# A change to a kernel

A Trainium2 kernel in raw Bass. Each change is traced through the code before it is run; then its result is given, and at the end why.

## The inputs

From the reference program:

~~~python
kernel_name = 'mk_gnn_resnorm_d2_gnn_r8_6d0a05'
~~~

The reference program's inputs, by name, type and shape:

~~~text
x: float32 [50000, 16]
src: int32 [850000]
dst: int32 [850000]
edge_type_6: int32 [850000]
edge_type_8: int32 [850000]
L0_gnn_W: float32 [5, 8, 8]
L0_gnn_Bv: float32 [5, 8]
L1_gnn_W1: float32 [8, 16, 16]
L1_gnn_root1: float32 [16, 16]
L1_gnn_b1: float32 [16]
L1_gnn_W2: float32 [8, 16, 16]
L1_gnn_root2: float32 [16, 16]
L1_gnn_b2: float32 [16]
~~~

## The kernel

This version passes the check below. Parts that the changes do not touch are left out, as marked.

~~~python
import concourse.bass as bass
from concourse import mybir
from contextlib import ExitStack
F32 = mybir.dt.float32
BF16 = mybir.dt.bfloat16
U16 = mybir.dt.uint16
I16 = mybir.dt.int16
I32 = mybir.dt.int32
ALU = mybir.AluOpType
ACT = mybir.ActivationFunctionType
AX = mybir.AxisListType
P = 128
FEAT = 16
NODES1 = 50000
EDGES = 850000
CH = 8
NODES0 = NODES1 // CH
ROW0 = CH * FEAT
TYPES0 = 5
RELS = 8
EPS = 1e-5
TILES = 6656
LISTS = P
PER = TILES // LISTS
COLS = PER * P
LAST_VALID = EDGES - (LISTS - 1) * COLS
FULL_TILES = EDGES // P
WINS = -(-NODES1 // P)
STEPS = 7040
SPAN_BITS = 6
SPAN = 1 << SPAN_BITS
SPANS = STEPS // SPAN
GROUP = 8
GROUPS = STEPS // GROUP
RING = 13
RTILES = RING * SPAN
TURNS = TILES // RTILES
HOLD = -(-(WINS - 1 + SPAN - 1) // SPAN)
ACC_WINS = 400
WINS0 = -(-NODES0 // P)
TAIL0 = NODES0 - (WINS0 - 1) * P
SPAN0 = 32
RING0 = 4
RTILES0 = RING0 * SPAN0
BLOCKS0 = TILES // SPAN0
PER_ROUND = 8
TILE_ROUNDS = BLOCKS0 // PER_ROUND
ROUNDS = -(-(FULL_TILES + WINS0) // (SPAN0 * PER_ROUND))
GATES = 220
PARTS = 4
TPW = 7
SETS = WINS0 // TPW
CHUNK = TPW * CH
assert TILES == TURNS * RTILES and TILES * P >= EDGES and STEPS >= FULL_TILES + WINS
assert STEPS - (WINS - 1) <= TILES and ACC_WINS >= WINS - 1 + GROUP and WINS0 == SETS * TPW
assert ROUNDS * PER_ROUND <= GATES and HOLD + 1 < RING and RING0 >= 3
class Steps:
    def __init__(self, eng, sem, done=0):
        self.eng, self.sem, self.n, self.done = eng, sem, 0, done
    def __call__(self, ins):
        ins.then_inc(self.sem, 1)
        self.n += 1
    def wait(self):
        self.eng.wait_ge(self.sem, self.done + self.n)
class Scope:
    def __init__(self, nc, ctx, prefix):
        self.nc, self.ctx, self.prefix = nc, ctx, prefix
        self.sems = []
        ctx.callback(self.clear)
    def clear(self):
        if self.sems:
            self.nc.clear_and_free_semaphores(self.sems)
            self.nc.all_engine_barrier()
    def sb(self, name, shape, dt=F32):
        return self.ctx.enter_context(self.nc.sbuf_tensor(f"{self.prefix}_{name}", shape, dt))
    def ps(self, name, shape):
        return self.ctx.enter_context(self.nc.psum_tensor(f"{self.prefix}_{name}", shape, F32))
    def sem(self, name):
        self.sems.append(self.nc.alloc_semaphore(name=f"{self.prefix}_{name}"))
        return self.sems[-1]
    def block(self):
        return self.ctx.enter_context(self.nc.Block())
def fetch(pool, out, table, idx, count, landed):
    for j in range(count):
        pool.indirect_dma_start(out=out[:, j, :], out_offset=None, in_=table,
                                in_offset=bass.IndirectOffsetOnAxis(ap=idx[:, j:j + 1], axis=0)).then_inc(landed, 16)
def load_x(eng, env, x_sb, landed):
    eng.dma_start(x_sb[:, 0:WINS0 - 1, :], env.x[0:(WINS0 - 1) * P * CH, :]
                  .rearrange("(t n o) b -> n t (o b)", n=P, o=CH)).then_inc(landed, 16)
    eng.dma_start(x_sb[0:TAIL0, WINS0 - 1, :], env.x[(WINS0 - 1) * P * CH:NODES1, :]
                  .rearrange("(n o) b -> n (o b)", o=CH)).then_inc(landed, 16)
LIST_PARTS = ((0, 112), (112, 127))
def load_list(eng, to, frm, landed):
    for a, z in LIST_PARTS:
        eng.dma_start(to[a:z, :], frm[a * COLS:z * COLS].rearrange("(p c) -> p c", c=COLS)).then_inc(landed, 16)
    eng.dma_start(to[LISTS - 1:LISTS, 0:LAST_VALID],
                  frm[(LISTS - 1) * COLS:EDGES].rearrange("(p c) -> p c", p=1)).then_inc(landed, 16)
def stage_edges(nc, env):
    width = TYPES0 * ROW0
    with ExitStack() as ctx:
        s = Scope(nc, ctx, "ed")
        src = s.sb("src", [P, COLS], I32)
        typ6 = s.sb("typ6", [P, COLS], I32)
        typ8 = s.sb("typ8", [P, COLS], I32)
        flat = s.sb("flat", [P, COLS])
        x_sb = s.sb("x_sb", [P, WINS0, ROW0])
# ... lines 107 to 135 left out
        got = s.sb("got", [P, SPAN // PARTS, P], I32)
        pad = s.sb("pad", [16, (TILES * P - EDGES) // 16], I32)
        turn_ps = [s.ps(f"turn_ps{b}", [P, 512]) for b in range(2)]
        mul_ps = s.ps("mul_ps", [P, 2, 512])
        bend_ps = s.ps("bend_ps", [P, 512])
        wide_ps = [s.ps(f"wide_ps{b}", [P, 4, P]) for b in range(2)]
        small_in, x_in, last_in, src_in, type6_in, type8_in, dst_stored, padded, iotas = map(s.sem, (
            "small_in", "x_in", "last_in", "src_in", "type6_in", "type8_in", "dst_stored", "padded", "iotas"))
        mix_ready, staged, turned, back, multiplied, read_out, step = map(s.sem, (
            "mix_ready", "staged", "turned", "back", "multiplied", "read_out", "step"))
        below_ready, bend_ready, steps_ready, tables_ready, tables_out, tables_back = map(s.sem, (
            "below_ready", "bend_ready", "steps_ready", "tables_ready", "tables_out", "tables_back"))
        got_in, got_ready, got_turned, got_used = [s.sem(f"got_in{b}") for b in range(PARTS)], s.sem("got_ready"), s.sem(
            "got_turned"), s.sem("got_used")
        idx0_ready, idx1_ready, wide_turned, wide_read, idx_out = map(s.sem, (
            "idx0_ready", "idx1_ready", "wide_turned", "wide_read", "idx_out"))
        stored = [s.sem(f"stored{b}") for b in range(2)]
        block = s.block()
        table0 = env.table0.rearrange("(n r) f -> n (r f)", n=NODES0)
        batches = PER // 4
        half, part = SPAN // 2, SPAN // PARTS
        @block.sync
        def _(sp):
            sp.wait_ge(padded, 1)
            strided = env.dst[0:FULL_TILES * P].rearrange("(t q) -> t q", q=P)[:, P - 1:P]
            for a, z in LIST_PARTS:
                sp.dma_start(last_i[a:z, :], strided[a * PER:z * PER, :].rearrange("(p k) q -> p (k q)", k=PER)
                             ).then_inc(last_in, 16)
            left = FULL_TILES - (LISTS - 1) * PER
            sp.dma_start(last_i[LISTS - 1:LISTS, 0:left], strided[(LISTS - 1) * PER:, :].rearrange(
                "(p k) q -> p (k q)", k=left)).then_inc(last_in, 16)
            sp.wait_ge(padded, 2)
            load_x(sp, env, x_sb, x_in)
            sp.dma_start(env.dst_d[0:EDGES].rearrange("(a b) -> a b", a=2000),
                         env.dst.rearrange("(a b) -> a b", a=2000)).then_inc(dst_stored, 16)
            sp.dma_start(env.dst_d[EDGES:].rearrange("(a b) -> a b", a=16), pad[:, :]).then_inc(dst_stored, 16)
            sp.dma_start(env.gate_t[0:1, 0:BLOCKS0], env.dst[0:(BLOCKS0 - 1) * SPAN0 * P + 1]
                         [0::SPAN0 * P].rearrange("(a k) -> a k", a=1)).then_inc(dst_stored, 16)
            sp.wait_ge(padded, 5)
            load_list(sp, src, env.src, src_in)
            load_list(sp, typ6, env.type6, type6_in)
            load_list(sp, typ8, env.type8, type8_in)
            for t in range(WINS0):
                rows = TAIL0 if t == WINS0 - 1 else P
                sp.wait_ge(read_out, t + 1)
                sp.dma_start(table0[t * P:t * P + rows, :], out[0:rows, t % 2, :]).then_inc(stored[t % 2], 16)
            sp.wait_ge(tables_ready, 1)
            for to, frm in ((env.step_d, step_v), (env.step0_d, step_v0)):
                sp.dma_start(to.rearrange("(p j) -> p j", j=SPAN), frm[0:SPANS, :]).then_inc(tables_out, 16)
            for to, frm in ((env.first_d, first_w), (env.first0_d, first_w0)):
                sp.dma_start(to.rearrange("(p j) -> p j", j=SPAN // GROUP), frm[0:SPANS, :]).then_inc(tables_out, 16)
            sp.dma_start(env.gate_d.rearrange("(p j) -> p j", j=2), gate_w[0:SPANS, :]).then_inc(tables_out, 16)
            sp.dma_start(env.need_d.rearrange("(p j) -> p j", j=1), need[0:SPANS, :]).then_inc(tables_out, 16)
            sp.wait_ge(tables_out, 96)
            for to, frm in ((env.steps, env.step_d), (env.steps0, env.step0_d), (env.firsts, env.first_d),
                            (env.firsts0, env.first0_d), (env.gate_w, env.gate_d), (env.needs, env.need_d)):
                sp.dma_start(to[:, :], frm.rearrange("(a k) -> a k", a=1)).then_inc(tables_back, 16)
            sp.wait_ge(wide_read, batches)
            sp.dma_start(env.idx0_d, typ6[:, :]).then_inc(idx_out, 16)
            sp.wait_ge(wide_read, 2 * batches)
            sp.dma_start(env.idx1_d, typ8[:, :]).then_inc(idx_out, 16)
            sp.wait_ge(idx_out, 32)
            sp.wait_ge(tables_back, 96)
            sp.wait_ge(dst_stored, 48)
            for b in range(2):
                sp.wait_ge(stored[b], 16 * ((WINS0 + 1 - b) // 2))
        @block.gpsimd
        def _(pool):
            nc.gpsimd.iota(win_id[:, :], pattern=[[1, WINS]], base=0, channel_multiplier=0,
                           allow_small_or_imprecise_dtypes=True).then_inc(iotas, 1)
            nc.gpsimd.iota(step_id[:, :], pattern=[[1, SPAN]], base=0, channel_multiplier=SPAN,
                           allow_small_or_imprecise_dtypes=True).then_inc(iotas, 1)
            nc.gpsimd.iota(env.lane_id[:, :], pattern=[[1, P]], base=0, channel_multiplier=0,
                           allow_small_or_imprecise_dtypes=True).then_inc(iotas, 1)
            nc.gpsimd.iota(env.rel_id[:, :], pattern=[[1, RELS]], base=0, channel_multiplier=0,
                           allow_small_or_imprecise_dtypes=True).then_inc(iotas, 1)
            pool.wait_ge(steps_ready, 1)
            pool.wait_ge(dst_stored, 48)
            rows = env.dst_d.rearrange("(t q) -> t q", q=P)
            for b in range(PARTS):
                if b:
                    pool.wait_ge(got_turned, b * part // 4)
                fetch(pool, got[0:SPANS], rows, step_i[0:SPANS, b * part:(b + 1) * part], part, got_in[b])
        @block.scalar
        def _(act):
            for i in range(CH):
                act.dma_start(rep[i * FEAT:(i + 1) * FEAT, :],
                              env.w0[i:i + 1, :].to_broadcast([FEAT, TYPES0 * CH])).then_inc(small_in, 16)
            act.dma_start(bias_in[:, :], env.b0.rearrange("(a t) o -> a (t o)", a=1)).then_inc(small_in, 16)
            act.dma_start(env.ident[:, :], env.eye).then_inc(small_in, 16)
            act.wait_ge(x_in, 32)
            def stage(t):
                if t > 1:
                    act.wait_ge(turned, t - 1)
                nc.scalar.copy(xt[:, t % 2, :], x_sb[:, t, :]).then_inc(staged, 1)
            stage(0)
            for t in range(WINS0):
                if t + 1 < WINS0:
                    stage(t + 1)
                act.wait_ge(turned, t + 1)
                if t > 1:
                    act.wait_ge(multiplied, t - 1)
                nc.scalar.copy(x_turned[:, t % 2, :], turn_ps[t % 2][:, 0:P]).then_inc(back, 1)
                act.wait_ge(multiplied, t + 1)
                if t > 1:
                    act.wait_ge(stored[t % 2], 16 * (t // 2))
                nc.scalar.copy(out[:, t % 2, 0:512], mul_ps[:, 0, :])
                nc.scalar.copy(out[:, t % 2, 512:width], mul_ps[:, 1, 0:width - 512]).then_inc(read_out, 1)
            def turned_lists(to, done):
                view = to[:, :].rearrange("q (p k) -> q k p", k=PER)
                for n in range(batches):
                    act.wait_ge(wide_turned, done + n + 1)
                    nc.scalar.copy(view[:, 4 * n:4 * n + 4, :], wide_ps[n % 2][:, :, :]).then_inc(wide_read, 1)
            act.wait_ge(idx0_ready, 1)
            turned_lists(typ6, 0)
            by_step = env.local[:, :].rearrange("e (p j) -> e j p", j=SPAN)
            for n in range(SPAN // 4):
                act.wait_ge(got_turned, n + 1)
                nc.scalar.copy(by_step[:, 4 * n:4 * n + 4, :], turn_ps[n % 2][:, :].rearrange(
                    "e (j p) -> e j p", j=4)[:, :, 0:SPANS]).then_inc(got_used, 1)
            act.wait_ge(idx1_ready, 1)
            turned_lists(typ8, batches)
        @block.tensor
        def _(pe):
            pe.wait_ge(small_in, 16 * (CH + 2))
            pe.wait_ge(below_ready, 1)
            nc.tensor.matmul(bend_ps[:, 0:WINS], ones[:, :], below[:, :], start=True, stop=True
                             ).then_inc(bend_ready, 1)
            pe.wait_ge(mix_ready, 1)
            def turn(t):
                pe.wait_ge(staged, t + 1)
                if t > 1:
                    pe.wait_ge(back, t - 1)
                nc.tensor.transpose(turn_ps[t % 2][:, 0:P], xt[:, t % 2, :], env.ident[:, :]).then_inc(turned, 1)
            turn(0)
            for t in range(WINS0):
                if t + 1 < WINS0:
                    turn(t + 1)
                pe.wait_ge(back, t + 1)
                if t:
                    pe.wait_ge(read_out, t)
                for k, (a, z) in enumerate(((0, 512), (512, width))):
                    nc.tensor.matmul(mul_ps[:, k, 0:z - a], x_turned[:, t % 2, :], mix[:, a:z], start=True, stop=False)
                    last = nc.tensor.matmul(mul_ps[:, k, 0:z - a], one_row[:, :], bias_row[:, a:z],
                                            start=False, stop=True)
                last.then_inc(multiplied, 1)
            def turn_lists(ready, done):
                pe.wait_ge(ready, 1)
                for n in range(batches):
                    if done + n > 1:
                        pe.wait_ge(wide_read, done + n - 1)
                    for j in range(4):
                        k = 4 * n + j
                        last = nc.tensor.transpose(wide_ps[n % 2][:, j, :], flat[:, k * P:(k + 1) * P], env.ident[:, :])
                    last.then_inc(wide_turned, 1)
            turn_lists(idx0_ready, 0)
            pe.wait_ge(back, WINS0)
            for n in range(SPAN // 4):
                if n % (part // 4) == 0:
                    pe.wait_ge(got_ready, n // (part // 4) + 1)
                if n > 1:
                    pe.wait_ge(got_used, n - 1)
                for j in range(4):
                    k = (4 * n + j) % part
                    last = nc.tensor.transpose(turn_ps[n % 2][:, j * P:j * P + SPANS],
                                               got[0:SPANS, k, :].bitcast(F32), env.ident[0:SPANS, 0:SPANS])
                last.then_inc(got_turned, 1)
            turn_lists(idx1_ready, batches)
        @block.vector
        def _(dve):
            st = Steps(dve, step)
            nc.vector.memset(last_i[:, :], NODES1).then_inc(padded, 1)
            nc.vector.memset(x_sb[:, WINS0 - 1, :], 0.0)
            nc.vector.memset(pad[:, :], NODES1)
            nc.vector.memset(env.gate_t[:, :], NODES1).then_inc(padded, 1)
            nc.vector.memset(src[:, LAST_VALID:], 0).then_inc(padded, 1)
            nc.vector.memset(typ6[:, LAST_VALID:], 0).then_inc(padded, 1)
            nc.vector.memset(typ8[:, LAST_VALID:], 0).then_inc(padded, 1)
            nc.vector.memset(one_row[:, :], 1.0)
            st(nc.vector.memset(ones[:, :], 1.0))
# ... lines 316 to 322 left out
            for a, z in ((0, 256), (256, WINS)):
# ... lines 324 to 329 left out
                st.wait()
            dve.sem_inc(below_ready, 1)
            dve.wait_ge(small_in, 16 * (CH + 2))
            st(nc.vector.tensor_reduce(lane[:, :], env.ident[:, :].rearrange("p (o b) -> p b o", b=FEAT),
# ... lines 334 to 340 left out
            st.wait()
            dve.sem_inc(mix_ready, 1)
            dve.wait_ge(bend_ready, 1)
            st(nc.vector.tensor_tensor(bend[:, :], bend_ps[:, 0:WINS], win_id[:, :], ALU.add))
            st.wait()
            lasts = WINS - 1
            for b in range(2):
                view = cmp[:, 0:half * lasts].rearrange("p (j w) -> p j w", w=lasts)
                st(nc.vector.tensor_tensor(view, bend[:, 0:lasts].unsqueeze(1).to_broadcast([P, half, lasts]),
                                           step_id[:, b * half:(b + 1) * half].unsqueeze(2)
                                           .to_broadcast([P, half, lasts]), ALU.is_lt))
                st.wait()
                st(nc.vector.tensor_reduce(step_w[:, b * half:(b + 1) * half], view, AX.X, ALU.add))
                st.wait()
            st(nc.vector.tensor_tensor(step_t[:, :], step_id[:, :], step_w[:, :], ALU.subtract))
            st.wait()
            st(nc.vector.tensor_copy(step_i[:, :], step_t[:, :]))
            st.wait()
            dve.sem_inc(steps_ready, 1)
            grouped = step_w[:, :].rearrange("p (g j) -> p g j", j=GROUP)
            st(nc.vector.tensor_tensor(step_c[:, :].rearrange("p (g j) -> p g j", j=GROUP), grouped,
# ... lines 362 to 409 left out
def stage_sum0(nc, env):
    with ExitStack() as ctx:
        s = Scope(nc, ctx, "s0")
        rows = s.sb("rows", [P, RTILES0, ROW0])
        idx = s.sb("idx", [P, RING0, SPAN0], I32)
# ... lines 415 to 418 left out
        start, free, hot_ready, multiplied, added = map(s.sem, ("start", "free", "hot_ready", "multiplied", "added"))
        idx_in = [s.sem(f"idx_in{b}") for b in range(RING0)]
        landed = [s.sem(f"landed{b}") for b in range(RING0)]
# ... lines 422 to 425 left out
            def load(k):
                return eng.value_load(gate[0:1, bass.ds(k, 1)])
# ... lines 428 to 435 left out
        def _(sp):
            def body(b, turn, k):
                sp.wait_ge(free, k + 1)
                sp.dma_start(idx[:, b, :], env.idx0_d[:, bass.ds(k * SPAN0, SPAN0)]).then_inc(idx_in[b], 16)
            each_block(sp, env.gate_t, NODES0, TILE_ROUNDS, body)
        @block.gpsimd
        def _(pool):
            pool.wait_ge(start, 1)
            def body(b, turn, k):
                pool.wait_ge(idx_in[b], (turn + 1) * 16)
                pool.sem_inc(claimed, 1)
                fetch(pool, rows[:, b * SPAN0:(b + 1) * SPAN0], env.table0, idx[:, b], SPAN0, landed[b])
            each_block(pool, env.gate_t, NODES0, TILE_ROUNDS, body)
        @block.tensor
        def _(pe):
            pe.wait_ge(start, 1)
            pe.sem_inc(free, 2)
            def body(b, turn, k):
                with pe.If(pe.value_load(env.gate_t[0:1, bass.ds(k, 1)]) < NODES0):
                    pe.wait_ge(landed[b], (turn + 1) * (16 * SPAN0))
                for g in range(per):
                    _, where = nc.values_load_multi_w_load_instructions(
                        env.steps0[0:1, bass.ds(k * SPAN0 + g * GROUP, GROUP)], engines=[pe.engine],
                        min_val=0, max_val=RTILES0 * GROUP - 1)
                    pe.wait_ge(hot_ready, k * per + g + 1)
                    pe.wait_ge(added, k * per + g + 1)
                    for c in range(2):
                        nc.tensor.matmul(ps[g % 2][:, c * 512:(c + 1) * 512], zero[:, 0:P], zero[:, :],
                                         start=True, stop=False, skip_group_check=True)
                    for j, v in enumerate(where):
                        last = nc.tensor.matmul(ps[g % 2][:, bass.ds((v % GROUP) * ROW0, ROW0)], hot[:, g % 2, j, :],
                                                rows[:, bass.ds(v // GROUP, 1), :].rearrange("e a f -> e (a f)"),
                                                start=False, stop=True, skip_group_check=True)
                    last.then_inc(multiplied, 1)
                pe.sem_inc(free, 1)
            each_block(pe, env.gate_w, WINS0, ROUNDS, body)
        @block.vector
        def _(dve):
            nc.vector.memset(zero[:, :], 0.0)
            nc.vector.memset(env.acc0[:, :, :], 0.0)
            nc.vector.tensor_copy(iota_ps[:, 0:P], env.lane_id[:, :])
            nc.vector.memset(rows[:, :, :], 0.0).then_inc(start, 1)
            dve.wait_ge(start, 1)
            dve.sem_inc(added, 2)
            def body(b, turn, k):
                def add(g):
                    first = dve.value_load(env.firsts0[0:1, bass.ds(k * per + g, 1)], min_val=0, max_val=WINS0)
                    at = env.acc0[:, bass.ds(first, GROUP), :]
                    dve.wait_ge(multiplied, k * per + g + 1)
                    dve.wait_ge(added, k * per + g + 2)
                    nc.vector.tensor_tensor(at, at, ps[g % 2][:, :].rearrange("n (w f) -> n w f", f=ROW0),
                                            ALU.add).then_inc(added, 1)
                for g in range(per):
                    if g > 1:
                        add(g - 2)
                    local = env.local[:, bass.ds(k * SPAN0 + g * GROUP, GROUP)]
                    nc.vector.tensor_tensor(hot[:, g % 2, :, :], iota_ps[:, 0:P].unsqueeze(1).to_broadcast(
                        [P, GROUP, P]), local.unsqueeze(2).to_broadcast([P, GROUP, P]), ALU.is_equal
                        ).then_inc(hot_ready, 1)
                add(per - 2)
                add(per - 1)
            each_block(dve, env.gate_w, WINS0, ROUNDS, body)
# ... lines 498 to 516 left out
class Table:
    def __init__(self, nc, env, s, values, weights, table, root_d, root_sb, by_window):
        self.nc, self.env, self.values = nc, env, values
        self.root_d, self.root_sb, self.by_window = root_d, root_sb, by_window
# ... lines 521 to 536 left out
    def load_weights(self, eng):
        for i in range(CH):
            eng.dma_start(self.rep[i * FEAT:(i + 1) * FEAT, 0:RELS * FEAT].rearrange("b (r c) -> b r c", c=FEAT),
                          self.w.rearrange("r b c -> b r c")).then_inc(self.weights_in, 16)
            eng.dma_start(self.rep[i * FEAT:(i + 1) * FEAT, RELS * FEAT:], self.root).then_inc(self.weights_in, 16)
    def make_mix(self, dve):
        nc, st = self.nc, Steps(dve, self.mix_step)
# ... lines 544 to 555 left out
    def pe(self, pe):
        nc = self.nc
        pe.wait_ge(self.mix_ready, 1)
        def turn(t):
            pe.wait_ge(self.staged, t + 1)
            if t > 1:
                pe.wait_ge(self.back, t - 1)
            nc.tensor.transpose(self.turn_ps[t % 2][:, 0:P], self.xt[:, t % 2, :],
                                self.env.ident[:, :]).then_inc(self.turned, 1)
# ... lines 565 to 579 left out
        def stage(t):
            if t > 1:
                act.wait_ge(self.turned, t - 1)
            nc.scalar.copy(self.xt[:, t % 2, :], self.values[:, t, :]).then_inc(self.staged, 1)
        def turn_back(t):
            act.wait_ge(self.turned, t + 1)
            if t > 1:
                act.wait_ge(self.multiplied, t - 1)
            nc.scalar.copy(self.x_turned[:, t % 2, :], self.turn_ps[t % 2][:, 0:P]).then_inc(self.back, 1)
# ... lines 589 to 600 left out
    def dve(self, dve):
        nc = self.nc
        for t in range(WINS0):
            dve.wait_ge(self.multiplied, t + 1)
            if t > 1:
                dve.wait_ge(self.stored[t % 2], (t // 2) * self.per_tile())
            nc.vector.tensor_copy(self.out[:, t % 2, 512:1024], self.mul_ps[t % 2][:, 1, :])
            to = self.out[:, t % 2, 1024:] if self.root_d is not None else self.root_sb[:, t, :]
            nc.vector.tensor_copy(to, self.mul_ps[t % 2][:, 2, 0:ROW0]).then_inc(self.read_rest, 1)
    def per_tile(self):
        return 16 if self.root_d is None else 32
    def sp(self, sp):
        for t in range(WINS0):
            rows = TAIL0 if t == WINS0 - 1 and not self.by_window else P
            sp.wait_ge(self.read_out, t + 1)
            sp.wait_ge(self.read_rest, t + 1)
            at = slice(t * P * CH, t * P * CH + rows * CH)
            pattern = "(o n) c -> n o c" if self.by_window else "(n o) c -> n o c"
            sp.dma_start(self.flat[at, :].rearrange(pattern, o=CH), self.out[0:rows, t % 2, 0:self.width]
                         .rearrange("n (o c) -> n o c", o=CH)).then_inc(self.stored[t % 2], 16)
            if self.root_d is not None:
                at = slice(t * P * CH, (t + 1) * P * CH)
                sp.dma_start(self.root_d[at, :].rearrange("(n o) c -> n (o c)", o=CH),
                             self.out[:, t % 2, self.width:]).then_inc(self.stored[t % 2], 16)
        for b in range(2):
            sp.wait_ge(self.stored[b], self.per_tile() * ((WINS0 + 1 - b) // 2))
def stage_x1(nc, env, weights, table):
    slots = WINS0 * CH
    with ExitStack() as ctx:
# ... lines 630 to 638 left out
        def _(sp):
            sp.wait_ge(zeroed, 1)
            load_x(sp, env, x_sb, loaded)
            tb.load_weights(sp)
            sp.wait_ge(x1_ready, 1)
            sp.dma_start(env.x1_d.rearrange("(t n o) b -> n t (o b)", n=P, o=CH), x_sb[:, :, :]).then_inc(x1_stored, 16)
            tb.sp(sp)
            sp.wait_ge(x1_stored, 16)
        @block.scalar
        def _(act):
            act.wait_ge(var_ready, 1)
            nc.scalar.activation(var[:, :], var[:, :], ACT.Sqrt).then_inc(rooted, 1)
            tb.act(act)
        @block.tensor
        def _(pe):
            tb.pe(pe)
        @block.vector
        def _(dve):
            st = Steps(dve, step)
            nc.vector.memset(x_sb[:, WINS0 - 1, :], 0.0).then_inc(zeroed, 1)
            tb.make_mix(dve)
            dve.wait_ge(loaded, 32)
            layer0 = env.acc0[:, 0:WINS0, :]
            st(nc.vector.tensor_tensor(x_sb[:, :, :], x_sb[:, :, :], layer0, ALU.add))
            st.wait()
            def root():
                dve.sem_inc(var_ready, 1)
                dve.wait_ge(rooted, 1)
            layer_norm(nc, st, x_sb[:, :, :].rearrange("p t (o b) -> p (t o) b", b=FEAT),
                       layer0.rearrange("p t (o b) -> p (t o) b", b=FEAT), mean[:, :], var[:, :], slots, root)
            dve.sem_inc(x1_ready, 1)
            dve.sem_inc(tb.values_ready, 1)
            tb.dve(dve)
class Norm:
    def __init__(self, nc, env, s, ps):
        self.nc, self.env = nc, env
# ... lines 675 to 683 left out
        small = ps[:, 3584:4096]
        self.ends_ps = small[0:RELS, 0:2 * P].rearrange("r (j p) -> r j p", j=2)
        self.start_ps = small[:, 2 * P:2 * P + 2 * RELS].rearrange("p (j r) -> p j r", j=2)
        self.wide_ps = small[:, 0:2 * P].rearrange("p (j q) -> p j q", j=2)
        self.turn_ps = [ps[:, b * 512:(b + 1) * 512].rearrange("q (k p) -> q k p", k=4) for b in (5, 6)]
        self.before = s.sb("before", [P, 1], I32)
        self.after = s.sb("after", [P, 1], I32)
# ... lines 691 to 694 left out
        self.back_row = s.sb("back_row", [P, P])
        self.ends = s.sb("ends", [P, 2, RELS])
        self.carry_in = s.sb("carry_in", [RELS, 2, P])
        self.carry_row = s.sb("carry_row", [RELS, 2, P])
        self.start_row = s.sb("start_row", [RELS, 2, P])
        self.start = s.sb("start", [P, 2, RELS])
        (self.padded, self.type_in, self.dst_in, self.summed, self.wide_ready, self.wide_turned, self.turned,
         self.rows_ready, self.returned, self.step, self.norm_ready, self.list_turned, self.list_read) = map(s.sem, (
             "padded", "type_in", "dst_in", "summed", "wide_ready", "wide_turned", "turned", "rows_ready", "returned",
             "nstep", "norm_ready", "list_turned", "list_read"))
        self.batches = PER // 4
    def sp(self, sp):
        env = self.env
        sp.wait_ge(self.padded, 1)
        sp.dma_start(self.count[:, :].bitcast(I32), env.dst_d.rearrange("(p c) -> p c", c=COLS)
                     ).then_inc(self.dst_in, 16)
        sp.dma_start(self.before[1:P, :], env.dst_d[0:(P - 1) * COLS].rearrange("(p c) -> p c", c=COLS)
                     [:, COLS - 1:COLS]).then_inc(self.dst_in, 16)
        sp.dma_start(self.after[0:P - 1, :], env.dst_d[COLS:P * COLS].rearrange("(p c) -> p c", c=COLS)
                     [:, 0:1]).then_inc(self.dst_in, 16)
        load_list(sp, self.norm[:, :].bitcast(I32), env.type8, self.type_in)
    def pe(self, pe):
# ... lines 717 to 724 left out
        for j in range(2):
            nc.tensor.transpose(self.start_ps[:, j, :], self.start_row[:, j, :],
                                ident[0:RELS, 0:RELS]).then_inc(self.returned, 1)
        pe.wait_ge(self.norm_ready, 1)
        for n in range(self.batches):
# ... lines 730 to 735 left out
    def act(self, act):
        view = self.env.big0[:, :].rearrange("q (p k) -> q k p", k=PER)
        for n in range(self.batches):
            act.wait_ge(self.list_turned, n + 1)
            self.nc.scalar.copy(view[:, 4 * n:4 * n + 4, :], self.turn_ps[n % 2]).then_inc(self.list_read, 1)
    def dve(self, dve):
        nc, env = self.nc, self.env
        st = Steps(dve, self.step)
        nc.vector.memset(self.before[:, :], -1)
        nc.vector.memset(self.after[:, :], NODES1 + 1)
        nc.vector.memset(self.norm[:, :].bitcast(I32)[:, LAST_VALID:], 0).then_inc(self.padded, 1)
        dst = self.count[:, :].bitcast(I32)
# ... lines 748 to 763 left out
        for seg, col in ((self.in_first, first), (self.in_last, last)):
            st(nc.vector.tensor_scalar(seg, dst, col, -float(2 * RELS), ALU.is_equal, ALU.mult))
        st.wait()
        dve.sem_inc(self.wide_ready, 1)
        dve.wait_ge(self.type_in, 48)
        st(nc.vector.tensor_copy(self.rel, typ))
# ... lines 770 to 772 left out
        st.wait()
        for r in range(RELS):
            for j, seg in enumerate((self.in_first, self.in_last)):
                st(nc.vector.tensor_scalar(self.junk, seg, float(r - 2 * RELS), 0.0, ALU.is_equal, ALU.add,
                                           accum_out=self.ends[:, j, r:r + 1]))
                st.wait()
# ... lines 779 to 784 left out
        st.wait()
        dve.sem_inc(self.summed, 1)
        dve.wait_ge(self.turned, 2)
        cont = self.cont_row[0:RELS, 1:P]
        st(nc.vector.tensor_tensor(self.carry_in[:, 0, 1:P], cont, self.ends_ps[:, 1, 0:P - 1], ALU.mult))
        st(nc.vector.tensor_tensor(self.carry_in[:, 1, 0:P - 1], cont, self.ends_ps[:, 0, 1:P], ALU.mult))
        st.wait()
        st(nc.vector.tensor_tensor_scan(self.carry_row[:, 0, :], self.pass_row[0:RELS, :], self.carry_in[:, 0, :], 0.0,
                                        ALU.mult, ALU.add))
        st(nc.vector.tensor_tensor_scan(self.carry_row[:, 1, ::-1], self.back_row[0:RELS, ::-1],
                                        self.carry_in[:, 1, ::-1], 0.0, ALU.mult, ALU.add))
        st.wait()
        st(nc.vector.tensor_copy(self.start_row[:, 0, :], self.carry_row[:, 0, :]))
        st(nc.vector.tensor_tensor(self.start_row[:, 1, 0:P - 1], self.carry_row[:, 0, 1:P],
                                   self.carry_row[:, 1, 0:P - 1], ALU.add))
        st.wait()
        dve.sem_inc(self.rows_ready, 1)
        dve.wait_ge(self.returned, 2)
        st(nc.vector.tensor_copy(self.start[:, :, :], self.start_ps[:, :, :]))
        st.wait()
        count = self.count
        for r in range(RELS):
            st(nc.vector.tensor_scalar(self.mine, self.rel, float(r), None, ALU.is_equal))
            st.wait()
            st(nc.vector.tensor_tensor_scan(count[:, :], self.keep[:, 0:COLS], self.mine, self.start[:, 0, r:r + 1],
                                            ALU.mult, ALU.add))
            st.wait()
            st(nc.vector.tensor_tensor_scan(count[:, ::-1], self.keep[:, COLS:0:-1], count[:, ::-1],
                                            self.start[:, 1, r:r + 1], ALU.mult, ALU.max))
            st.wait()
            st(nc.vector.copy_predicated(self.norm[:, :], self.mine.bitcast(U16), count[:, :]))
            st.wait()
        st(nc.vector.tensor_scalar_max(self.norm[:, :], self.norm[:, :], 1.0))
        st.wait()
        st(nc.vector.reciprocal(self.norm[:, :], self.norm[:, :]))
        st.wait()
        dve.sem_inc(self.norm_ready, 1)
    def carry_col(self, st, dst, j):
        col = self.start[:, j, 0:1]
        at = 0 if j == 0 else COLS - 1
        st(self.nc.vector.tensor_copy(col, dst[:, at:at + 1]))
        return col
def stage_layer(nc, env, name, table, bias, first_layer):
    with ExitStack() as ctx:
        s = Scope(nc, ctx, name)
        rows = s.sb("rows", [P, RTILES, FEAT])
        idx = s.sb("idx", [P, RING, SPAN], I32)
        hot = s.sb("hot", [P, 2, GROUP, P])
        zero = s.sb("zero", [1, P])
        bias_in = s.sb("bias_in", [P, FEAT])
        ps = s.ps("ps", [P, 8 * 512])
        free, claimed, started, hot_ready, multiplied, added, scaled, root_in, other_in, bias_added = map(
            s.sem, ("free", "claimed", "started", "hot_ready", "multiplied", "added", "scaled",
                    "root_in", "other_in", "bias_added"))
        idx_in = [s.sem(f"idx_in{b}") for b in range(RING)]
        landed = [s.sem(f"landed{b}") for b in range(RING)]
        norm = Norm(nc, env, s, ps) if first_layer else None
        sums = [ps[:, b * 512:b * 512 + GROUP * FEAT] for b in range(2)]
        lane_ps = ps[:, 2 * 512:2 * 512 + P]
        acc, root = env.acc, env.root
        per = SPAN // GROUP
        by_node = lambda d: d.rearrange("(w n) f -> n w f", n=P)
        block = s.block()
        @block.sync
        def _(sp):
            for b in range(RING):
                sp.dma_start(idx[:, b, :], env.idx1_d[:, b * SPAN:(b + 1) * SPAN]).then_inc(idx_in[b], 16)
            if norm:
                norm.sp(sp)
            sp.dma_start(bias_in[:, :], bias.rearrange("(a c) -> a c", a=1).to_broadcast([P, FEAT])
                         ).then_inc(root_in, 16)
            sp.wait_ge(started, 1)
            if first_layer:
                sp.dma_start(root, by_node(env.root1_d)).then_inc(root_in, 16)
            else:
                sp.dma_start(env.x1, by_node(env.x1_d)).then_inc(other_in, 16)
            with sp.Fori(0, TURNS - 1) as i:
                for b in range(RING):
                    sp.wait_ge(landed[b], (i + 1) * (16 * SPAN))
                    sp.dma_start(idx[:, b, :], env.idx1_d[:, bass.ds((i + 1) * RTILES + b * SPAN, SPAN)]
                                 ).then_inc(idx_in[b], 16)
            if not first_layer:
                sp.wait_ge(other_in, 16)
        @block.gpsimd
        def _(pool):
            pool.sem_inc(free, RING)
            with pool.Fori(0, TURNS) as i:
                for b in range(RING):
                    pool.wait_ge(idx_in[b], (i + 1) * 16)
                    pool.wait_ge(free, i * RING + b + 1)
                    pool.sem_inc(claimed, 1)
                    fetch(pool, rows[:, b * SPAN:(b + 1) * SPAN], table, idx[:, b], SPAN, landed[b])
        @block.scalar
        def _(act):
            if norm:
                norm.act(act)
                act.wait_ge(norm.list_read, norm.batches)
            with act.Fori(0, TURNS) as i:
                for b in range(RING):
                    act.wait_ge(landed[b], (i + 1) * (16 * SPAN))
                    for j in range(SPAN):
                        at = rows[:, b * SPAN + j, :]
                        last = nc.scalar.activation(at, at, ACT.Copy,
                                                    scale=env.big0[:, bass.ds((i * RING + b) * SPAN + j, 1)])
                    last.then_inc(scaled, 1)
        @block.tensor
        def _(pe):
            if norm:
                norm.pe(pe)
            pe.wait_ge(started, 1)
            def span(m):
                for g in range(per):
                    _, where = nc.values_load_multi_w_load_instructions(
                        env.steps[0:1, bass.ds(m * SPAN + g * GROUP, GROUP)], engines=[pe.engine],
                        min_val=0, max_val=RTILES * GROUP - 1)
                    pe.wait_ge(hot_ready, m * per + g + 1)
                    pe.wait_ge(added, m * per + g + 1)
                    nc.tensor.matmul(sums[g % 2], zero[:, :], zero[:, :], start=True, stop=False,
                                     skip_group_check=True)
                    for j, v in enumerate(where):
                        last = nc.tensor.matmul(sums[g % 2][:, bass.ds((v % GROUP) * FEAT, FEAT)], hot[:, g % 2, j, :],
                                                rows[:, bass.ds(v // GROUP, 1), :].rearrange("e a f -> e (a f)"),
                                                start=False, stop=True, skip_group_check=True)
                    last.then_inc(multiplied, 1)
            def wait_tiles(m):
                need = pe.value_load(env.needs[0:1, bass.ds(m, 1)], min_val=1, max_val=TURNS * RING)
                pe.wait_ge(scaled, need)
            with pe.Fori(0, HOLD) as m:
                wait_tiles(m)
                span(m)
            with pe.Fori(HOLD, SPANS) as m:
                wait_tiles(m)
                span(m)
                pe.sem_inc(free, 1)
        @block.vector
        def _(dve):
            if norm:
                norm.dve(dve)
                dve.wait_ge(norm.list_read, norm.batches)
            nc.vector.memset(zero[:, :], 0.0)
            nc.vector.memset(acc[:, :, :], 0.0)
            nc.vector.tensor_copy(lane_ps, env.lane_id[:, :]).then_inc(started, 1)
            dve.wait_ge(started, 1)
            dve.sem_inc(added, 2)
            def span(m):
                def add(g):
                    first = dve.value_load(env.firsts[0:1, bass.ds(m * per + g, 1)], min_val=0, max_val=WINS - 1)
                    at = acc[:, bass.ds(first, GROUP), :]
                    dve.wait_ge(multiplied, m * per + g + 1)
                    dve.wait_ge(added, m * per + g + 2)
                    nc.vector.tensor_tensor(at, at, sums[g % 2].rearrange("n (w f) -> n w f", f=FEAT), ALU.add
                                            ).then_inc(added, 1)
                for g in range(per):
                    if g > 1:
                        add(g - 2)
                    local = env.local[:, bass.ds(m * SPAN + g * GROUP, GROUP)]
                    nc.vector.tensor_tensor(hot[:, g % 2, :, :], lane_ps.unsqueeze(1).to_broadcast([P, GROUP, P]),
                                            local.unsqueeze(2).to_broadcast([P, GROUP, P]), ALU.is_equal
                                            ).then_inc(hot_ready, 1)
                add(per - 2)
                add(per - 1)
            with dve.Fori(0, SPANS) as m:
                span(m)
            dve.wait_ge(root_in, 32 if first_layer else 16)
            nc.vector.tensor_tensor(root, root, bias_in[:, :].unsqueeze(1).to_broadcast([P, CH * WINS0, FEAT]),
                                    ALU.add).then_inc(bias_added, 1)
            dve.wait_ge(bias_added, 1)
            dve.wait_ge(added, GROUPS + 2)
            nodes = acc[:, 0:CH * WINS0, :]
            nc.vector.tensor_tensor(nodes, nodes, root, ALU.add).then_inc(bias_added, 1)
            dve.wait_ge(bias_added, 2)
            if first_layer:
                nc.vector.tensor_scalar(nodes, nodes, 0.0, None, ALU.max).then_inc(bias_added, 1)
                dve.wait_ge(bias_added, 3)
def stage_middle(nc, env, weights, table):
    with ExitStack() as ctx:
        s = Scope(nc, ctx, "mid")
        values = env.acc[:, 0:CH * WINS0, :].rearrange("n (t o) f -> n t (o f)", o=CH)
        root = env.root.rearrange("n (t o) f -> n t (o f)", o=CH)
        tb = Table(nc, env, s, values, weights, table, None, root, True)
        block = s.block()
        @block.sync
        def _(sp):
            tb.load_weights(sp)
            tb.sp(sp)
        @block.scalar
        def _(act):
            tb.act(act)
        @block.tensor
        def _(pe):
            tb.pe(pe)
        @block.vector
        def _(dve):
            tb.make_mix(dve)
            dve.sem_inc(tb.values_ready, 1)
            tb.dve(dve)
def stage_output(nc, env):
    with ExitStack() as ctx:
        s = Scope(nc, ctx, "end")
        big = s.sb("big", [P, CHUNK, FEAT])
        stat1 = s.sb("stat1", [P, CHUNK])
        stat2 = s.sb("stat2", [P, CHUNK])
        step, asked, answered, finished, stored = map(s.sem, ("step", "asked", "answered", "finished", "stored"))
        block = s.block()
        @block.sync
        def _(sp):
            for c in range(TPW):
                sp.wait_ge(finished, c + 1)
                a, z = c * CHUNK, min((c + 1) * CHUNK, WINS - 1)
                sp.dma_start(env.out[a * P:z * P, :].rearrange("(w n) f -> n w f", n=P), env.acc[:, a:z, :]
                             ).then_inc(stored, 16)
            rest = NODES1 - (WINS - 1) * P
            sp.dma_start(env.out[(WINS - 1) * P:NODES1, :], env.acc[0:rest, WINS - 1, :]).then_inc(stored, 16)
            sp.wait_ge(stored, 16 * (TPW + 1))
        @block.scalar
        def _(act):
            for c in range(TPW):
                here = env.acc[:, c * CHUNK:(c + 1) * CHUNK, :]
                act.wait_ge(asked, c * 3 + 1)
                nc.scalar.activation(big[:, :, :], here, ACT.Exp).then_inc(answered, 1)
                act.wait_ge(asked, c * 3 + 2)
                nc.scalar.activation(stat1[:, :], stat1[:, :], ACT.Ln).then_inc(answered, 1)
                act.wait_ge(asked, c * 3 + 3)
                nc.scalar.activation(stat2[:, :], stat2[:, :], ACT.Sqrt).then_inc(answered, 1)
        @block.vector
        def _(dve):
            st = Steps(dve, step)
            stat = lambda v: v.unsqueeze(2).to_broadcast([P, CHUNK, FEAT])
            for c in range(TPW):
                here = env.acc[:, c * CHUNK:(c + 1) * CHUNK, :]
                x1 = env.x1[:, c * CHUNK:(c + 1) * CHUNK, :]
                def ask(n):
                    dve.sem_inc(asked, 1)
                    dve.wait_ge(answered, c * 3 + n)
                st(nc.vector.tensor_reduce(stat1[:, :], here, AX.X, ALU.max))
                st.wait()
                st(nc.vector.tensor_tensor(here, here, stat(stat1[:, :]), ALU.subtract))
                st.wait()
                ask(1)
                st(nc.vector.tensor_reduce(stat1[:, :], big[:, :, :], AX.X, ALU.add))
                st.wait()
                ask(2)
                st(nc.vector.tensor_tensor(here, here, stat(stat1[:, :]), ALU.subtract))
                st.wait()
                st(nc.vector.tensor_tensor(here, here, x1, ALU.add))
                st.wait()
                layer_norm(nc, st, here, big[:, :, :], stat1[:, :], stat2[:, :], CHUNK, lambda: ask(3))
                dve.sem_inc(finished, 1)
class Env:
    pass
def gnn_layers(nc, x, src, dst, type6, type8, w0, b0, w1, root1, bias1, w2, root2, bias2, eye, out):
    env = Env()
    env.x, env.src, env.dst, env.type6, env.type8, env.eye, env.out = x, src, dst, type6, type8, eye, out
    env.w0, env.b0 = w0, b0
    dram = lambda name, shape, dt=F32: nc.dram_tensor(name, shape, dt, kind="Internal").ap()
    env.dst_d = dram("dst_d", (TILES * P,), I32)
    env.idx0_d = dram("idx0_d", (P, TILES), I32)
    env.idx1_d = dram("idx1_d", (P, TILES), I32)
    env.step_d = dram("step_d", (STEPS,), I16)
    env.step0_d = dram("step0_d", (STEPS,), I16)
    env.first_d = dram("first_d", (GROUPS,), I32)
    env.first0_d = dram("first0_d", (GROUPS,), I32)
    env.gate_d = dram("gate_d", (GATES,), I32)
    env.need_d = dram("need_d", (SPANS,), I32)
    env.table0 = dram("table0", (NODES0 * TYPES0, ROW0))
    nodes = WINS0 * CH * P
    table1 = dram("table1", (NODES1 * RELS, FEAT))
    table2 = dram("table2", (nodes * RELS, FEAT))
    env.root1_d = dram("root1_d", (nodes, FEAT))
    env.x1_d = dram("x1_d", (nodes, FEAT))
    with ExitStack() as ctx:
        ctx.enter_context(nc.allow_non_contiguous_dma(reason="single columns of the edge list; nodes by window"))
        s = Scope(nc, ctx, "all")
        env.ident = s.sb("ident", [P, P])
        env.lane_id = s.sb("lane_id", [P, P])
        env.rel_id = s.sb("rel_id", [P, RELS])
        env.local = s.sb("local", [P, STEPS], BF16)
        env.steps = s.sb("steps", [1, STEPS], I16)
        env.firsts = s.sb("firsts", [1, GROUPS], I32)
        env.needs = s.sb("needs", [1, SPANS], I32)
        with ExitStack() as early:
            e = Scope(nc, early, "early")
            env.steps0 = e.sb("steps0", [1, STEPS], I16)
            env.firsts0 = e.sb("firsts0", [1, GROUPS], I32)
            env.gate_w = e.sb("gate_w", [1, GATES], I32)
            env.gate_t = e.sb("gate_t", [1, GATES], I32)
            stage_edges(nc, env)
            env.acc0 = e.sb("acc0", [P, WINS0 + GROUP, ROW0])
            stage_sum0(nc, env)
            stage_x1(nc, env, (w1, root1), table1)
        env.big0 = s.sb("big0", [P, COLS])
        env.big1 = s.sb("big1", [P, COLS])
        env.big2 = s.sb("big2", [P, COLS])
        env.big3 = s.sb("big3", [P, COLS + 8])
        env.acc = env.big1[:, 0:ACC_WINS * FEAT].rearrange("n (w f) -> n w f", f=FEAT)
        env.root = env.big2[:, 0:CH * WINS0 * FEAT].rearrange("n (w f) -> n w f", f=FEAT)
        env.x1 = env.big3[:, 0:CH * WINS0 * FEAT].rearrange("n (w f) -> n w f", f=FEAT)
# ... lines 1082 to 1085 left out
def kernel(**inputs):
    import numpy as _np
    import concourse.bacc as _bacc
    from concourse import mybir as _mybir
    from concourse.bass_utils import run_bass_kernel_spmd as _run
    nc = _bacc.Bacc("TRN2", target_bir_lowering=False, num_devices=1)
    names = ["x", "src", "dst", "edge_type_6", "edge_type_8", "L0_gnn_W", "L0_gnn_Bv", "L1_gnn_W1",
             "L1_gnn_root1", "L1_gnn_b1", "L1_gnn_W2", "L1_gnn_root2", "L1_gnn_b2", "eye"]
    arrays, args = {}, []
    for name in names:
        a = _np.eye(P, dtype=_np.float32) if name == "eye" else _np.asarray(inputs[name])
        if name == "L0_gnn_W":
            a = a.transpose(2, 0, 1).reshape(CH, TYPES0 * CH)
        a = _np.ascontiguousarray(a)
        arrays[f"in_{name}_dram"] = a
        args.append(nc.dram_tensor(f"in_{name}_dram", a.shape, _mybir.dt.from_np(a.dtype), kind="ExternalInput").ap())
    args.append(nc.dram_tensor("out_0_dram", (NODES1, FEAT), _mybir.dt.float32, kind="ExternalOutput").ap())
# ... lines 1103 to 1106 left out
~~~

## The check

Each version is built for the chip and then run in the instruction-level simulator with its race detector on. The run must end, and the outputs must be finite and agree with the reference within bounds. A version can fail by a data race, a semaphore race, a deadlock, NaN or inf, wrong values, a read of memory that it has not written, or a refusal by the build. The simulator fills memory that was never written with NaN and refuses most reads of bytes that still belong to an earlier tile.

## Change 1, to the kernel above

~~~diff
--- before.py
+++ after.py
@@ -33,6 +33,8 @@
 GROUP = 8
 GROUPS = STEPS // GROUP
 RING = 13
+BY_SP = 1
+BY_POOL = SPAN - BY_SP
 RTILES = RING * SPAN
 TURNS = TILES // RTILES
 HOLD = -(-(WINS - 1 + SPAN - 1) // SPAN)
@@ -193,8 +195,9 @@
             sp.wait_ge(wide_read, batches)
             sp.dma_start(env.idx0_d, typ6[:, :]).then_inc(idx_out, 16)
             sp.wait_ge(wide_read, 2 * batches)
-            sp.dma_start(env.idx1_d, typ8[:, :]).then_inc(idx_out, 16)
-            sp.wait_ge(idx_out, 32)
+            sp.dma_start(env.idx1_d[:, TILES:], typ8[:, 0:RTILES]).then_inc(idx_out, 16)
+            sp.dma_start(env.idx1_d[:, 0:TILES], typ8[:, :]).then_inc(idx_out, 16)
+            sp.wait_ge(idx_out, 48)
             sp.wait_ge(tables_back, 96)
             sp.wait_ge(dst_stored, 48)
             for b in range(2):
@@ -830,6 +833,7 @@
         rows = s.sb("rows", [P, RTILES, FEAT])
         idx = s.sb("idx", [P, RING, SPAN], I32)
         hot = s.sb("hot", [P, 2, GROUP, P])
+        row_idx = s.sb("row_idx", [1, 2, P], I32)
         zero = s.sb("zero", [1, P])
         bias_in = s.sb("bias_in", [P, FEAT])
         ps = s.ps("ps", [P, 8 * 512])
@@ -838,31 +842,64 @@
                     "root_in", "other_in", "bias_added"))
         idx_in = [s.sem(f"idx_in{b}") for b in range(RING)]
         landed = [s.sem(f"landed{b}") for b in range(RING)]
+        rows_in = [s.sem(f"rows_in{b}") for b in range(RING)]
+        row_idx_in, rows_claimed = s.sem("row_idx_in"), s.sem("rows_claimed")
         norm = Norm(nc, env, s, ps) if first_layer else None
         sums = [ps[:, b * 512:b * 512 + GROUP * FEAT] for b in range(2)]
         lane_ps = ps[:, 2 * 512:2 * 512 + P]
         acc, root = env.acc, env.root
         per = SPAN // GROUP
+        table_rows = NODES1 * RELS
         by_node = lambda d: d.rearrange("(w n) f -> n w f", n=P)
         block = s.block()
         @block.sync
         def _(sp):
-            for b in range(RING):
-                sp.dma_start(idx[:, b, :], env.idx1_d[:, b * SPAN:(b + 1) * SPAN]).then_inc(idx_in[b], 16)
+            def load_idx(n, b):
+                at = bass.ds(n * SPAN, SPAN) if not isinstance(n, int) else slice(n * SPAN, (n + 1) * SPAN)
+                sp.dma_start(idx[:, b, :], env.idx1_d[:, at]).then_inc(idx_in[b], 16)
+            def load_row_idx(n, half):
+                at = bass.ds(n * SPAN + BY_POOL, 1) if not isinstance(n, int) else slice(
+                    n * SPAN + BY_POOL, (n + 1) * SPAN)
+                sp.dma_start(row_idx[:, half, :], env.idx1_d[:, at].rearrange("q a -> a q")).then_inc(row_idx_in, 16)
+            def turn(i):
+                for b in range(RING):
+                    n = i * RING + b
+                    half = n % 2 if isinstance(i, int) else bass.ds(n % 2, 1)
+                    sp.wait_ge(row_idx_in, 16 * (n + 1))
+                    load_row_idx(n + 1, (n + 1) % 2 if isinstance(i, int) else bass.ds((n + 1) % 2, 1))
+                    sp.wait_ge(free, n + 1)
+                    sp.sem_inc(rows_claimed, 1)
+                    for c in range(P // 4):
+                        _, where = nc.values_load_multi_w_load_instructions(
+                            row_idx[0:1, half, 4 * c:4 * c + 4], engines=[sp.engine],
+                            min_val=0, max_val=table_rows - 1)
+                        for j, v in enumerate(where):
+                            q = 4 * c + j
+                            sp.dma_start(rows[q:q + 1, b * SPAN + BY_POOL, :], table[bass.ds(v, 1), :]
+                                         ).then_inc(rows_in[b], 16)
+                    if isinstance(i, int) and n == 0:
+                        continue
+                    sp.wait_ge(landed[b - 1], (16 * BY_POOL) * ((i + 1) if b else i))
+                    load_idx(n + RING - 1, (b - 1) % RING)
+            for b in range(RING - 1):
+                load_idx(b, b)
+            load_row_idx(0, 0)
             if norm:
                 norm.sp(sp)
             sp.dma_start(bias_in[:, :], bias.rearrange("(a c) -> a c", a=1).to_broadcast([P, FEAT])
                          ).then_inc(root_in, 16)
+            load_idx(RING - 1, RING - 1)
+            turn(0)
             sp.wait_ge(started, 1)
             if first_layer:
                 sp.dma_start(root, by_node(env.root1_d)).then_inc(root_in, 16)
             else:
                 sp.dma_start(env.x1, by_node(env.x1_d)).then_inc(other_in, 16)
-            with sp.Fori(0, TURNS - 1) as i:
-                for b in range(RING):
-                    sp.wait_ge(landed[b], (i + 1) * (16 * SPAN))
-                    sp.dma_start(idx[:, b, :], env.idx1_d[:, bass.ds((i + 1) * RTILES + b * SPAN, SPAN)]
-                                 ).then_inc(idx_in[b], 16)
+            with sp.Fori(1, TURNS) as i:
+                turn(i)
+            for b in range(RING):
+                sp.wait_ge(idx_in[b], 16 * (TURNS + 1 if b < RING - 1 else TURNS))
+            sp.wait_ge(row_idx_in, 16 * (TURNS * RING + 1))
             if not first_layer:
                 sp.wait_ge(other_in, 16)
         @block.gpsimd
@@ -873,7 +910,7 @@
                     pool.wait_ge(idx_in[b], (i + 1) * 16)
                     pool.wait_ge(free, i * RING + b + 1)
                     pool.sem_inc(claimed, 1)
-                    fetch(pool, rows[:, b * SPAN:(b + 1) * SPAN], table, idx[:, b], SPAN, landed[b])
+                    fetch(pool, rows[:, b * SPAN:(b + 1) * SPAN], table, idx[:, b], BY_POOL, landed[b])
         @block.scalar
         def _(act):
             if norm:
@@ -881,7 +918,8 @@
                 act.wait_ge(norm.list_read, norm.batches)
             with act.Fori(0, TURNS) as i:
                 for b in range(RING):
-                    act.wait_ge(landed[b], (i + 1) * (16 * SPAN))
+                    act.wait_ge(landed[b], (i + 1) * (16 * BY_POOL))
+                    act.wait_ge(rows_in[b], (i + 1) * (16 * BY_SP * P))
                     for j in range(SPAN):
                         at = rows[:, b * SPAN + j, :]
                         last = nc.scalar.activation(at, at, ACT.Copy,
@@ -1039,7 +1077,7 @@
     dram = lambda name, shape, dt=F32: nc.dram_tensor(name, shape, dt, kind="Internal").ap()
     env.dst_d = dram("dst_d", (TILES * P,), I32)
     env.idx0_d = dram("idx0_d", (P, TILES), I32)
-    env.idx1_d = dram("idx1_d", (P, TILES), I32)
+    env.idx1_d = dram("idx1_d", (P, TILES + RTILES), I32)
     env.step_d = dram("step_d", (STEPS,), I16)
     env.step0_d = dram("step0_d", (STEPS,), I16)
     env.first_d = dram("first_d", (GROUPS,), I32)
~~~

### Trace

1. Hunks in order.
 - Constants: `BY_SP = 1`, `BY_POOL = 63`.
 - stage_edges: `idx1_d` is written in two parts, and the wait on `idx_out` goes from 32 to 48.
 - stage_layer: adds `row_idx` [1,2,128] I32, thirteen `rows_in` semaphores, `row_idx_in` and `rows_claimed`.
 - SP: new `load_idx`, `load_row_idx` and `turn`. The idx prefetch moves, and end waits on `idx_in` and `row_idx_in` are added.
 - Pool: `fetch` takes 63 columns instead of 64.
 - ACT: waits on `landed` with 63 and on `rows_in`.
 - `idx1_d` grows to TILES + RTILES columns.

2. Sizes. RTILES = 13·64 = 832, TURNS = 8, SPANS = 110, HOLD = ceil(453/64) = 8. `idx1_d` has 7488 columns. Its columns 0..6655 come from `typ8[:, :]` and 6656..7487 from `typ8[:, 0:RTILES]`, 832 columns each way. Both DMAs follow `sp.wait_ge(wide_read, 2 * batches)`, so all of `typ8` is in place. Three DMAs increment `idx_out` to 48, the value waited for. The largest idx read is n = 103, block 103 + 12 = 115, columns 7360..7423. The largest row read is n = 104, column 104·64 + 63 = 6719. Both are written columns inside the tensor.

3. Does each idx slot hold the right block? The initial loads give block b in slot b for 0..11, and slot 12 after the bias DMA. At step n = 0, `continue` skips the load. At n = 1, `landed[0]` reaches 1008 and `load_idx(13, 0)` runs: block 13 into slot 0. At n = 13 (i = 1, b = 0) the wait is on `landed[-1]`, slot 12, at 1008·1, then block 25 goes into slot 12; 25 mod 13 = 12. At n = 103, `landed[11]` at 1008·8 precedes block 115 into slot 11. The awaited gather has finished with the old indices, so the overwrite is ordered.

4. `idx_in` totals. Slots 0..11 get 1 + 8 = 9 loads; slot 12 gets 1 + 7 = 8. The end waits are 16·9 and 16·8, matching. Pool's wait `(i + 1) * 16` for a slot always precedes the gather whose landing lets SP issue the next load, so at most one load per slot is open. The extra blocks 104..115 are awaited at the end and never gathered.

5. `row_idx`. Step n waits for 16·(n+1), then issues load n+1 into the other half. Only one load on that semaphore is ever in flight, so partial increments cannot mix. Does load n+1 overwrite the half still being read for n−1? The reads of n−1 are SP register loads earlier in the same stream, and every loaded value addresses a row DMA that SP has already issued before reaching load n+1. The loads must have returned for those issues. The final wait is 16·105, and loads are n = 0..104, 105 of them.

6. Contents: `env.idx1_d[:, at].rearrange("q a -> a q")` places lane q's index for column n·64+63 at position q. The row DMA writes `rows[q:q+1, b * SPAN + BY_POOL, :]`, the cell that Pool's `range(63)` no longer fills. The old table index and lane are kept. Each is 16 floats from one table row into one partition; such a plain DMA may start at any partition. Index bound 399999 equals NODES1·8 − 1; padded edges were set to zero in `src` and `typ8`. The lines composing the index are left out.

7. `rows_in` counts: 128 DMAs of 16 give 2048 per turn, and ACT waits `(i + 1) * (16 * 1 * 128)`, i.e. the full total: 2048, then 16384 on the last turn. Many DMAs share the semaphore, but the Trainium skill's DMA warning concerns waiting for part of a shared count; here only the whole count is used. The next turn's DMAs into this slot need `free`, which follows PE use, which follows `scaled`, which ACT increments after its wait. No later increment can satisfy an earlier wait.

8. Is reuse of a rows cell safe for SP? The wait is `sp.wait_ge(free, n + 1)`, the same threshold as Pool. Block n = 13 needs free = 14, given after span 8. It overwrites block 0. Span 8 starts at step 512, whose lowest tile is 512 − 390 = 122, block 1; block 0 was last read in span 7. The bare `pe.sem_inc` is not a matmul completion signal, as the skill's PSUM warning says, but during span 8 PE waited `added` up to 8·8+7+1 = 72, i.e. 70 adds after the initial 2, covering all 64 groups of spans 0..7. Those matmuls are complete. For n = 103 span 98 plays the same part.

9. Deadlock. Before `turn(0)` SP has issued norm's loads and slot 12, so DVE's norm and Pool are both fed. Turn 0 needs `free` up to 13, which Pool gives at its start, plus `landed` of slots 0..11, which Pool reaches without PE. SP then waits `started`, which DVE gives after norm. Later, step n waits for `landed` of n−1, whose idx was loaded twelve steps earlier and whose `free` value n is already passed. Block n needs span n−5, and that span needs at most tiles up to block n−5. No cycle.

10. `root` is loaded after `started` but before turns 1..7, and DVE waits `root_in` only at the end. It still writes `big2` after norm finished.

11. Space: shared buffers 106528 + 14080 + 14080 + 3520 + 440 + 1056 = 139704 bytes. The layer has 53248 + 3328 + 8192 + 1024 + 512 + 64 = 66368. Norm's printed buffers are 512 + 64 + 3·1024 + 64 + 8 = 3720. Sum 209792 against about 212,800, leaving about 3,000; Norm's remaining allocations are left out. The change adds 1024, so a refusal cannot be shown. Semaphores in the layer: 10 + 26 + 15 + 13 = 64, under the 256 on the core, of which some are reserved.

12. Operand form: inside `Fori`, `half` is `bass.ds(…, 1)`, so `row_idx[:, half, :]` is [1,1,128] against a [1,128] source, and the register loads see [1,1,4]. Element counts agree; whether the builder wants equal ranks, the Trainium skill does not say. This stays a residual risk, not a finding. `%` on a loop expression has the precedent `v % GROUP`.

13. Weighing: no fault was reached. The riskiest access is SP's row DMA into a reused `rows` cell, closed by `sp.wait_ge(free, n + 1)` together with PE's `added` waits. The remaining doubts are the rank mismatch and the unprinted part of the space total. The forecast is a pass.

Verdict before the run: it passes the check (chance of passing: 66 in 100).

### Result

The version passed the check. It also gave the right result on a Trainium2 chip.

## Why change 1 passed

A near version read memory that it had not written, or went out of bounds:

~~~text
RuntimeError: Attempt to read data for DRAM tensor idx1_d accessed memory that's uninitialized
~~~

From that version to this one:

~~~diff
--- before.py
+++ after.py
@@ -196,6 +196,7 @@
             sp.dma_start(env.idx0_d, typ6[:, :]).then_inc(idx_out, 16)
             sp.wait_ge(wide_read, 2 * batches)
+            sp.dma_start(env.idx1_d[:, TILES:], typ8[:, 0:RTILES]).then_inc(idx_out, 16)
             sp.dma_start(env.idx1_d[:, 0:TILES], typ8[:, :]).then_inc(idx_out, 16)
-            sp.wait_ge(idx_out, 32)
+            sp.wait_ge(idx_out, 48)
             sp.wait_ge(tables_back, 96)
             sp.wait_ge(dst_stored, 48)
@@ -898,5 +899,5 @@
                 turn(i)
             for b in range(RING):
-                sp.wait_ge(idx_in[b], 16 * (TURNS + 1))
+                sp.wait_ge(idx_in[b], 16 * (TURNS + 1 if b < RING - 1 else TURNS))
             sp.wait_ge(row_idx_in, 16 * (TURNS * RING + 1))
             if not first_layer:
~~~

The prefetch runs past the edge list, and this is where it could most easily have broken. At step n, `turn` issues `load_row_idx(n + 1, …)` and `load_idx(n + RING - 1, …)`, and n goes up to 103. The first load past column 6655 is the one at n = 92: block 104, columns 6656 to 6719. The last block is 115, ending at column 7423. `load_row_idx(104, …)` reads column 6719.

Three lines keep these reads right. `idx1_d` has `TILES + RTILES` = 7488 columns. `sp.dma_start(env.idx1_d[:, TILES:], typ8[:, 0:RTILES])` writes columns 6656 to 7487, and `sp.wait_ge(idx_out, 48)` waits for all three stores.

The near version lacked that store and waited for 32. Its message names a read of uninitialized `idx1_d`. The message gives no instruction; by the code the first such read issued is the load of block 104. The rule comes from the checker: for most reads, this one included, memory must be written before it is read.

The values in blocks 104 to 115 are never gathered, since Pool stops at block 103 and SP reads row indices only up to n = 103. By the code, then, the missing store alone would not have changed the output.

The second differing line mends another fault, which the message does not report. The near version waited for `16 * (TURNS + 1)` = 144 on every `idx_in`, but slot 12 gets only eight loads, which is 128, so by the code SP would have waited there for ever. That version was not run on a chip.

Reuse of `rows` is held by `sp.wait_ge(free, n + 1)` and PE's waits on `added`.

The trace in hindsight. The forecast was right. Step 2 decided it: it matched the furthest prefetch columns, 7423 and 6719, to the added store and to the wait for 48. Step 4 counted eight loads for slot 12 and so cleared the end wait that the near version had wrong. Step 8 closed the reuse of `rows`.

One count is loose. Step 9 says that at step n the awaited block's idx "was loaded twelve steps earlier"; block n−1 is loaded at step n−13, twelve steps before step n−1 but thirteen before step n, where the wait stands. The deadlock argument does not depend on it.

Step 6 rested on left-out lines for the index and on the unsupported "DMA may start at any partition"; step 7 and step 9 lean on `needs`, whose computation is left out. The result settles the doubts of steps 11 and 12: the build found space and accepted the operand with `half` as a `bass.ds`.

To carry over. When a change makes a loop prefetch beyond its last used block, compute the furthest index that the last trip reads, and check that the buffer is both large enough and written there, with the stores waited for, even if the values are never used.
